# A change to a kernel

A Trainium2 kernel in raw Bass. Each change is traced through the code before it is run; then its result is given, and at the end why.

## The inputs

The reference program's inputs, by name, type and shape:

~~~text
L0_attn_hidden_states: float32 [4, 512, 256]
L0_attn_w_qkv: float32 [768, 256]
L0_attn_w_o: float32 [256, 256]
L0_ffn_Wg: float32 [256, 8]
L0_ffn_w1: float32 [8, 256, 1024]
L0_ffn_w2: float32 [8, 1024, 256]
~~~

## The kernel

This version passes the check below. Parts that the changes do not touch are left out, as marked.

~~~python
import itertools
from contextlib import ExitStack
import concourse.bass as bass
from concourse import mybir
F32 = mybir.dt.float32
F32R = mybir.dt.float32r
BF16 = mybir.dt.bfloat16
F16 = mybir.dt.float16
I32 = mybir.dt.int32
ALU = mybir.AluOpType
ACT = mybir.ActivationFunctionType
AX_X = mybir.AxisListType.X
P = 128
BATCH, SEQ, D = 4, 512, 256
TOK = BATCH * SEQ
T = TOK // P
DK = D // P
FF = 1024
FT = FF // P
E, K = 8, 2
CAP = -(-5 * TOK * K // (4 * E))
ST = CAP // P
LC = E * ST
# ... lines 24 to 28 left out
class Chain:
    def __init__(self, engine, semaphore):
        self.engine, self.semaphore, self.count = engine, semaphore, 0
    def __call__(self, *instructions):
        for instruction in instructions:
            self.count += 1
            instruction.then_inc(self.semaphore, 1)
        self.engine.wait_ge(self.semaphore, self.count)
class Constants:
    def __init__(self, nc, enter):
        def sb(name, shape, dtype=F32):
            return enter(nc.sbuf_tensor(name, shape, dtype))
        self.identity = sb("identity", [P, P])
        self.identity_bf = sb("identity_bf", [P, P], BF16)
        self.earlier = sb("earlier", [P, P], BF16)
        self.ones_wide = sb("ones_wide", [P, 2 * P], BF16)
# ... lines 45 to 55 stand in the diff
        self.hide_half_t = sb("hide_half_t", [P, 2, P], BF16)
        self.filled = enter(nc.semaphore("filled"))
        self.turn_ready = enter(nc.semaphore("turn_table_ready"))
        self.ready = enter(nc.semaphore("tables_ready"))
    def fill(self, pool):
        pool.memset(self.ones_wide[:], 1.0).then_inc(self.turn_ready, 1)
        pool.memset(self.identity[:], 0.0).then_inc(self.filled, 1)
        pool.wait_ge(self.filled, 1)
        pool.affine_select(self.identity[:], self.identity[:], [[-1, P]], ALU.not_equal, 1.0, base=0,
                           channel_multiplier=1).then_inc(self.turn_ready, 1)
        pool.memset(self.mean_of[:], 1.0 / D).then_inc(self.turn_ready, 1)
        for table, value in ((self.identity_bf, 0.0), (self.earlier, 1.0), (self.not_first, 1.0), (self.pick, 0.0),
# ... lines 68 to 79 stand in the diff
                           channel_multiplier=-1).then_inc(self.filled, 1)
        pool.affine_select(self.not_first[:], self.not_first[:], [[0, E], [1, T]], ALU.is_gt, 0.0, base=0,
                           channel_multiplier=0).then_inc(self.filled, 1)
# ... lines 83 to 89 stand in the diff
                                   channel_multiplier=1).then_inc(self.filled, 1)
                pool.affine_select(self.hide_half[rows, part, :], self.hide_half[rows, part, :], [[-1, P]], ALU.is_ge, NEG,
# ... lines 92 to 98 stand in the diff
        self.x, self.xn = x, xn
        self.stats = stats
        self.moments = moments
        self.variance = enter(nc.sbuf_tensor(f"{tag}_variance", [P, T], F32))
        self.minus_half = enter(nc.sbuf_tensor(f"{tag}_minus_half", [P, T], F32))
# ... lines 104 to 109 left out
    def statistics(self, v, chain, loaded, first, count):
        v.wait_ge(loaded, 16)
        for t in range(first, first + count):
            last = v.bn_stats(self.stats[:, t, :], self.x[:, t, :])
        chain(last)
        self.aggregate(v, first, count)
# ... lines 116 to 120 left out
    def inverses(self, pool, chain, counted):
# ... lines 122 to 133 left out
        pool.tensor_scalar(self.offset[:], scratch, -1.0, 0.0, ALU.mult, ALU.add).then_inc(self.has_offset, 1)
    def rows(self, act, first, count, normed):
# ... lines 136 to 139 left out
class Router:
    def __init__(self, nc, enter, tag):
        self.logits = enter(nc.sbuf_tensor(f"{tag}_logits", [P, T, E], F32))
# ... lines 143 to 147 left out
class AttentionWeights:
    def __init__(self, nc, enter):
# ... lines 150 to 152 left out
        self.loaded = enter(nc.semaphore("aw_loaded"))
        self.turned = enter(nc.semaphore("aw_turned"))
        self.hi_done = enter(nc.semaphore("aw_hi_done"))
    def load(self, sp, w_qkv, w_o):
        for i in range(4):
            rows = w_qkv[i * P:(i + 1) * P, :].rearrange("(a o d) c -> o d a c", a=4, o=2)
# ... lines 159 to 162 left out
    def part(self, tile, k):
        return tile[:, 8 * k:8 * k + 8, :].rearrange("p (n i) c -> p n (i c)", n=2)
def spin(pe, const, bank, count):
    for _ in range(count):
        pe.matmul(bank[:, 0:2 * P], const.ones, const.ones_wide[:], start=True, stop=True)
def row_tiles(rows, first, count):
    return rows[first * P:(first + count) * P, :].rearrange("(t p) c -> p t c", p=P)
def feed_forward(nc, const, tag, x, stats, router, first_w, x_rows, sum_rows, xn_rows, Wg, w1, w2, first_phase, rows_stored, aw=None, w_qkv=None,
                 w_o=None):
    with ExitStack() as stack:
        enter = stack.enter_context
        def sb(name, shape, dtype=F32, enter=enter):
            return enter(nc.sbuf_tensor(f"{tag}_{name}", shape, dtype))
        def sem(name):
            return enter(nc.semaphore(f"{tag}_{name}"))
# ... lines 178 to 192 left out
        with ExitStack() as early:
            def eb(name, shape, dtype=F32):
                return sb(name, shape, dtype, early.enter_context)
            xn = eb("xn", [P, T, D])
            if first_phase:
                x_t = eb("x_t", [P, DK, TOK])
# ... lines 199 to 202 left out
            logits = router.logits
# ... lines 204 to 209 left out
            exp_in = eb("exp_in", [P, T, E])
            exp_out = eb("exp_out", [P, T, E])
            shares = eb("shares", [P, T, E])
            taken = eb("taken", [P, E, T], BF16)
            running = eb("running", [P, E * T])
            before_bf = eb("before_bf", [P, E, T], BF16)
            product = eb("product", [P, K, T, E])
            start = eb("start", [P, K, T, E])
            over = eb("over", [P, K * T])
# ... lines 219 to 229 stand in the diff
        w1_lo.append(sb("w1_lo1", [P, DK, FF], F32R))
        w2_hi.append(sb("w2_hi1", [P, FT, D], F32R))
        w2_lo.append(sb("w2_lo1", [P, FT, D], F32R))
        ps_h = enter(nc.psum_tensor(f"{tag}_ps_h", [P, 2, 2, 512], F32))
        ps_o = enter(nc.psum_tensor(f"{tag}_ps_o", [P, 2, 512], F32))
# ... lines 235 to 256 stand in the diff
        h_made, h_hi_done, h_split = sem("h_made"), sem("h_hi_done"), sem("h_split")
        o_made, o_scaled = sem("o_made"), sem("o_scaled")
        added, listed, turn = sem("added"), sem("listed"), sem("turn")
        block = enter(nc.Block(no_gpsimd_drain=True))
# ... lines 261 to 265 left out
        def _(sp):
            def load_rows(c):
                sp.dma_start(x[:, c * CHUNK:(c + 1) * CHUNK, :], row_tiles(x_rows, c * CHUNK, CHUNK)).then_inc(x_loaded[c], 16)
            if first_phase:
                load_rows(0)
                sp.dma_start(wg[:], Wg.rearrange("(k p) e -> p k e", p=P)).then_inc(wg_loaded, 16)
                for c in range(1, T // CHUNK):
                    load_rows(c)
                sp.dma_start(w1_raw[:], w1[0].rearrange("(k p) f -> p k f", p=P)).then_inc(w1_loaded, 16)
            sp.dma_start(w2_raw[:], w2[0].rearrange("(f p) c -> p f c", p=P)).then_inc(w2_loaded, 16)
            if first_phase:
                aw.load(sp, w_qkv, w_o)
                for c in range(T // CHUNK):
                    sp.wait_ge(x_loaded[c], 16)
                    sp.dma_start(row_tiles(sum_rows, c * CHUNK, CHUNK), x[:, c * CHUNK:(c + 1) * CHUNK, :]).then_inc(x_copied, 16)
            for c in range(T // CHUNK):
                sp.wait_ge(normed[c], CHUNK)
                sp.dma_start(row_tiles(xn_rows, c * CHUNK, CHUNK)[:, :, 0:D], xn[:, c * CHUNK:(c + 1) * CHUNK, :]).then_inc(stored, 16)
# ... lines 284 to 288 left out
                sp.dma_start(w1_raw[:], w1[bass.ds(e, 1)].rearrange("o (k p) f -> p (o k) f", p=P)).then_inc(raw_loaded, 16)
                sp.dma_start(w2_raw[:], w2[bass.ds(e, 1)].rearrange("o (f p) c -> p (o f) c", p=P)).then_inc(raw_loaded, 16)
        @block.gpsimd
        def _(pool):
# ... lines 293 to 299 stand in the diff
            pool.wait_ge(below_ready, 1)
            pool.tensor_tensor(exp_in[:], below[:], norm.inverse[:].unsqueeze(2).broadcast_to([P, T, E]),
                               ALU.mult).then_inc(exp_asked, 1)
            pool.wait_ge(half_ready, 1)
            pool.tensor_tensor(shares[:], exp_out[:], taken[:].rearrange("p e t -> p t e"), ALU.mult).then_inc(shares_ready, 1)
            pool.wait_ge(shares_ready, 1)
            pool.tensor_tensor(shares[:], shares[:], best[:].unsqueeze(2).broadcast_to([P, T, E]), ALU.mult).then_inc(shares_ready, 1)
            pool.wait_ge(stored, 16 * (T // CHUNK + 1))
            if first_phase:
                pool.wait_ge(x_copied, 16 * (T // CHUNK))
# ... lines 310 to 323 left out
            def add_out(e, par):
                for s in range(ST):
                    pool.wait_ge(o_scaled, ST * e + s + 3)
                    pool.sem_inc(turn, 1)
                    pool.indirect_dma_start(sum_rows, bass.IndirectOffsetOnAxis(ap=add_now[par][:, s:s + 1], axis=0),
                                            scaled[par][:, s, :], None, bounds_check=last_row, oob_is_err=False,
                                            compute_op=ALU.add).then_inc(added, 16)
# ... lines 331 to 360 left out
        def _(act):
# ... lines 362 to 366 left out
            def rows(first, end):
# ... lines 368 to 432 left out
        def _(v):
# ... lines 434 to 440 left out
            def statistics(c):
                norm.statistics(v, chain, x_loaded[c], c * CHUNK, CHUNK)
# ... lines 443 to 461 left out
            scores = logits
            for k in range(K):
# ... lines 464 to 468 left out
                if k == 0:
                    chain(v.scalar_tensor_tensor(others[:], chosen[:, 0], NEG, logits[:], ALU.mult, ALU.add))
                    scores = others
# ... lines 472 to 484 left out
            v.tensor_tensor(product[:], chosen[:], ranks.unsqueeze(1).broadcast_to(all_pairs), ALU.mult).then_inc(chained, 1)
# ... lines 486 to 490 left out
            chain(v.tensor_scalar(tile_no[:], position[:], float(P), None, ALU.is_ge),
                  v.tensor_scalar(over[:], position[:], float(CAP), float(2 * LC), ALU.is_ge, ALU.mult),
                  v.tensor_scalar_mul(best[:], best[:], 0.5))
            v.sem_inc(half_ready, 1)
            chain(v.scalar_tensor_tensor(tile_no[:], position[:], float(2 * P), tile_no[:], ALU.is_ge, ALU.add),
                  v.tensor_tensor(column[:], column[:], over[:], ALU.add))
# ... lines 497 to 507 stand in the diff
            v.tensor_scalar(gather_index[:], ps_x[:, 1, 0:LC], -1.0, 0.0, ALU.add, ALU.max).then_inc(rows_listed, 1)
            chain(v.tensor_scalar(numbers[:], ps_x[:, 1, 0:LC], 0.5, float(FAR), ALU.is_lt, ALU.mult))
            chain(v.tensor_tensor(numbers[:], numbers[:], ps_x[:, 1, 0:LC], ALU.add))
            v.tensor_scalar_add(add_index[:], numbers[:], -1.0).then_inc(list_kept, 1)
            def split_x(e, par, b):
                s, n = XB[b]
                v.wait_ge(x_hi_done, len(XB) * e + b + 1)
                v.tensor_tensor(xt_lo[:, :, s * P:(s + n) * P],
                                ps_x[:, (par + b) % 2, :].rearrange("p (k c) -> p k c", k=DK)[:, :, 0:n * P],
# ... lines 517 to 547 left out
        def _(pe):
# ... lines 549 to 555 left out
            if first_phase:
                spin(pe, const, ps_x[:, 1, :], 16)
                for g in range(BATCH):
                    pe.wait_ge(x_loaded[g], 16)
                    for k in range(DK):
                        n = DK * g + k
                        if n >= 4:
                            pe.wait_ge(x_t_ready, n - 3)
# ... lines 564 to 566 left out
                        last.then_inc(turned, 1)
                    if g == 0:
                        spin(pe, const, ps_x[:, 1, :], 12)
                    if g == 1:
                        pe.wait_ge(wg_loaded, 16)
                        for k in range(DK):
                            last = pe.matmul(ps_x[:, 0, 0:E], const.mean_of[:], wg[:, k, :], start=(k == 0), stop=(k == DK - 1))
                        last.then_inc(gate_mean, 1)
                        spin(pe, const, ps_x[:, 1, :], 6)
                        pe.wait_ge(gate_centred, 1)
                    if g > 0:
                        last = wide_logits(g - 1)
                last.then_inc(logits_t_made, 1)
                pe.wait_ge(x_t_ready, DK * BATCH)
                for t in range(CHUNK):
                    at = (BATCH - 1) * SEQ + t * P
                    for k in range(DK):
                        last = pe.matmul(ps_x[:, 0, (t + 1) * E:(t + 2) * E], x_t[:, k, at:at + P], const.gate[:, k, :],
                                         start=(k == 0), stop=(k == DK - 1))
                last.then_inc(logits_made, 1)
                pe.wait_ge(logits_t_kept, 1)
                for j in range(CHUNK):
# ... lines 589 to 595 stand in the diff
                      start=False, stop=True).then_inc(positions_made, 1)
            if first_phase:
                pe.wait_ge(aw.loaded, 16 * 10)
                for k in range(DK):
                    for i in range(8):
# ... lines 601 to 613 stand in the diff
                    s0, n = XB[b]
                    pe.wait_ge(gathered[par][b], 16 * n * (i + 1))
                    pe.wait_ge(x_split, len(XB) * e + b + 1)
                    for k in range(DK):
                        for s in range(n):
                            at = k * 2 * P + s * P
                            last = pe.transpose(ps_x[:, (par + b) % 2, at:at + P],
                                                xg[par][:, s0 + s, k * P:(k + 1) * P], const.identity[:])
# ... lines 622 to 662 left out
def attention(nc, const, x, stats, router, first_w, x_rows, out_rows, aw, w1, rows_stored):
    HEADS, HD, STACK = 16, 16, 64
    QT = SEQ // P
    GROUP = 4
    UNITS = BATCH * HEADS // GROUP
    PER_BATCH = HEADS // GROUP
# ... lines 669 to 676 left out
    FIRST = -(PER_BATCH + 1)
    def batch_work(v):
        b, at = (v - FIRST) // PER_BATCH, (v - FIRST) % PER_BATCH
        if b >= BATCH:
            return []
        return [("rows", b)] if at == 0 else [("values_in", b)] if at == 2 else [("stacks", 2 * b + at // 2)]
    def step_plan(v):
        S = [[("scores", v + 2, n)] if 0 <= v + 2 < UNITS else [] for n in range(6)]
        N = [[("keys", v, i // 3, i % 3)] if 0 <= v < UNITS else [] for i in range(6)]
        work = batch_work(v)
        unit = v + 1 if 0 <= v + 1 < UNITS else None
        turns = [("turns", unit, head_turn(v))] if unit is not None or head_turn(v) else []
        outputs = [("outputs", v - 1, v - 2)] if 0 <= v - 1 < UNITS else []
# ... lines 690 to 697 stand in the diff
        if v == UNITS - 1:
            return N[0] + [("logits", 1)] + N[1] + N[2] + [("turn_x", 2)] + N[3] + outputs + N[4] + [("logits", 2)] + N[5]
        return (N[0] + S[0] + S[1] + N[1] + S[2] + N[2] + S[3] + N[3] + normal + turns + N[4] + S[4] + project +
                outputs + S[5] + work + N[5])
    def head_turn(v):
        if v >= PER_BATCH and v % 2 == 0:
# ... lines 704 to 710 stand in the diff
    PLAN += [("turns", None, (last, 0)), ("outputs", UNITS - 1, UNITS - 2), ("outputs", None, UNITS - 1),
             ("turns", None, (last, 1)), ("project", last), ("turn_x", last), ("logits", last)]
    FRONT_USERS = ("rows", "values_in", "stacks", "scores", "turns", "project", "turn_x", "logits")
    FRONT = [item for item in PLAN if item[0] in FRONT_USERS]
    KEYS = [item for item in PLAN if item[0] in ("keys", "outputs")]
    def by_scalar(item):
        what = item[0]
        return what in ("values_in", "keys", "turn_x") or (what in ("turns", "outputs") and item[1] is not None)
    def by_vector(item):
        what = item[0]
        return what in ("rows", "stacks", "scores", "project", "logits") or (what in ("turns", "outputs") and item[2] is not None
                                                                               and item[2] != -1)
    def counted(users, by):
        return list(itertools.accumulate(int(by(item)) for item in users))
    FRONT_A, FRONT_V = counted(FRONT, by_scalar), counted(FRONT, by_vector)
    KEYS_A, KEYS_V = counted(KEYS, by_scalar), counted(KEYS, by_vector)
    HI = [item for item in PLAN if item[0] in ("rows", "stacks") or (item[0] == "turns" and item[2] is not None)]
    FRONT_AT = {item: n for n, item in enumerate(FRONT)}
# ... lines 729 to 734 left out
    with ExitStack() as stack:
        enter = stack.enter_context
        def sb(name, shape, dtype=F32, enter=enter):
            return enter(nc.sbuf_tensor(f"at_{name}", shape, dtype))
        def sem(name):
            return enter(nc.semaphore(f"at_{name}"))
# ... lines 741 to 766 left out
        ps_front = enter(nc.psum_tensor("at_ps_front", [P, 4, 512], F32))
        ps_keys = enter(nc.psum_tensor("at_ps_keys", [P, 4, 512], F32))
        def front_banks(item):
            n = FRONT_AT[item] % 2
            return ps_front[:, 2 * n:2 * n + 2, :]
# ... lines 772 to 777 left out
        def flat(ap):
            return ap.rearrange("p a c -> p (a c)")
        x_loaded = [sem(f"x_loaded{c}") for c in range(BATCH)]
        front_made, front_a, front_v = sem("front_made"), sem("front_a"), sem("front_v")
        keys_made, keys_a, keys_v = sem("keys_made"), sem("keys_a"), sem("keys_v")
        hi_done, stack_in, max_in = sem("hi_done"), sem("stack_in"), sem("max_in")
        half_made, max_reset = sem("half_made"), sem("max_reset")
        minus_ready, cleared, rows_normed = sem("minus_ready"), sem("cleared"), sem("rows_normed")
        variance_ready, root_ready, normal_ready = sem("variance_ready"), sem("root_ready"), sem("normal_ready")
# ... lines 787 to 792 stand in the diff
        @block.sync
        def _(sp):
            def load_rows(g):
                sp.dma_start(x[:, QT * g:QT * (g + 1), :], row_tiles(x_rows, QT * g, QT)).then_inc(x_loaded[g], 16)
            for g in range(BATCH):
                load_rows(g)
            sp.dma_start(w1_raw, w1[0].rearrange("(k p) f -> p k f", p=P)).then_inc(w1_loaded, 16)
            def stacks(f):
                item = ("stacks", f)
                if f >= STACKS:
                    sp.wait_ge(keys_made, KEYS_AT[("keys", 2 * (f - STACKS) + 1, 1, 2)] + 1)
# ... lines 804 to 818 left out
                sp.wait_ge(front_v, FRONT_V[FRONT_AT[item]])
                place(q_stack, 2, pre_lo, 0)
                place(k_stack, 1, pre_lo, 1)
            def insert_max(v):
                sp.wait_ge(front_a, FRONT_A[FRONT_AT[TURNS_OF[v]]])
# ... lines 824 to 842 left out
        def _(pool):
# ... lines 844 to 852 left out
            def normalize(b):
                tiles = slice(QT * b, QT * (b + 1))
                r, s = inverse[:, tiles], scratch[:, tiles]
                pool.wait_ge(variance_ready, b + 1)
                if b == 0:
                    pool.wait_ge(ones_ready, 1)
                    pool.tensor_tensor(r, variance[:, tiles], minus_half[:, tiles], ALU.pow).then_inc(root_ready, 1)
                    return
                chain(pool.tensor_tensor(r, variance[:, tiles], minus_half[:, tiles], ALU.pow))
                chain(pool.tensor_tensor(s, r, r, ALU.mult))
                chain(pool.tensor_tensor(s, s, variance[:, tiles], ALU.mult))
                chain(pool.tensor_scalar(s, s, -0.5, 1.5, ALU.mult, ALU.add))
                chain(pool.tensor_tensor(r, r, s, ALU.mult))
                chain(pool.tensor_tensor(s, moments[:, tiles, 0], r, ALU.mult))
                chain(pool.tensor_scalar(offset[:, tiles], s, -1.0, 0.0, ALU.mult, ALU.add))
                pool.wait_ge(front_made, FRONT_AT[("rows", b - 1)] + 1)
                for j in range(QT):
                    t = QT * b + j
                    pool.tensor_scalar(xn[:, j, :], x[:, t, :], inverse[:, t:t + 1], offset[:, t:t + 1],
                                       ALU.mult, ALU.add).then_inc(rows_normed, 1)
            def clear(v, kt):
# ... lines 874 to 876 left out
                pool.affine_select(block_of, block_of, [[0, GROUP], [1, P]], ALU.is_ge, 0.0, base=0,
                                   channel_multiplier=-1).then_inc(cleared, 1)
# ... lines 879 to 891 left out
        def _(act):
            def halves(item, hi):
                act.wait_ge(half_made, HALF_AT[item] + 1)
                act.activation(hi[:, 0, :], front_banks(item)[:, 0, :], ACT.Copy).then_inc(hi_done, 1)
                act.wait_ge(front_made, FRONT_AT[item] + 1)
                act.activation(hi[:, 1, :], front_banks(item)[:, 1, :], ACT.Copy).then_inc(hi_done, 1)
            def rows(b):
                halves(("rows", b), xt[:, 0, :, :])
            def stacks(f):
# ... lines 901 to 903 left out
            def values_in(b):
# ... lines 905 to 907 left out
                act.wait_ge(front_made, FRONT_AT[item] + 1)
                act.activation(v_ones[b % 2][:].rearrange("p q h c -> p (q h) c")[:, :, 0:HD],
                               flat(front_banks(item)).rearrange("p (n c) -> p n c", c=HD), ACT.Copy).then_inc(front_a, 1)
            def turns(v, heads):
                item = ("turns", v, heads)
                act.wait_ge(front_made, FRONT_AT[item] + 1)
                banks = front_banks(item)
                if v is not None:
                    if v >= 2:
                        act.wait_ge(max_in, 16 * MAX_DMAS * (v - 1))
                    act.activation(max_t[v % 2][:], banks[0:8, 0, :], ACT.Copy).then_inc(front_a, 1)
                if heads is not None:
                    act.activation(heads_t_hi[:, heads[1], :], banks[:, 1, :], ACT.Copy).then_inc(hi_done, 1)
            def keys(v, p, j):
# ... lines 922 to 926 left out
            def outputs(v, before):
                item = ("outputs", v, before)
                if v is not None:
                    act.wait_ge(keys_made, KEYS_AT[item] + 1)
# ... lines 931 to 938 stand in the diff
                act.activation(first_w.hi[:], w1_raw, ACT.Copy).then_inc(w1_hi_done, 1)
            for item in PLAN:
                what, of = item[0], item[1:]
                if what in ("rows", "stacks", "values_in", "turns", "keys", "outputs", "turn_x", "weights"):
                    {"rows": rows, "stacks": stacks, "values_in": values_in, "turns": turns, "keys": keys,
                     "outputs": outputs, "turn_x": turn_x, "weights": weights}[what](*of)
        @block.vector
        def _(v_):
            chain = Chain(v_, chained)
            def low(item, to, hi):
                for half in range(2):
# ... lines 950 to 956 stand in the diff
                    last = v_.bn_stats(stats[:, t, :], x[:, t, :])
                chain(last)
                for t in range(QT * b, QT * (b + 1)):
# ... lines 960 to 966 stand in the diff
                    chain(v_.tensor_tensor(s, s, variance[:, tiles], ALU.mult))
                    chain(v_.tensor_scalar(s, s, -0.5, 1.5, ALU.mult, ALU.add))
                    chain(v_.tensor_tensor(r, r, s, ALU.mult))
                    for t in range(QT):
                        v_.tensor_scalar(xn[:, t, :], x[:, t, :], moments[:, t, 0:1], inverse[:, t:t + 1],
                                         ALU.subtract, ALU.mult).then_inc(normal_ready, 1)
            def rows(b):
                low(("rows", b), xt[:, 1, :, :], xt[:, 0, :, :])
            def stacks(f):
                if f > 0:
                    v_.wait_ge(stack_in, 16 * STACK_DMAS * f)
                low(("stacks", f), pre_lo, pre_hi)
            def scores(v, n):
                item = ("scores", v, n)
                qt, keys, pairs = score_shape(n)
                v_.wait_ge(front_made, FRONT_AT[item] + 1)
                banks = front_banks(item)[:, :, 0:len(pairs) * keys].rearrange("p o (a c) -> p o a c", c=keys)
                v_.reduce_max(maxima[v % 2][:, qt, :, pairs[0]:pairs[-1] + 1], banks, AX_X).then_inc(front_v, 1)
                if n == 5:
                    negate(v)
            def negate(v):
# ... lines 988 to 990 left out
                v_.wait_ge(front_v, FRONT_V[FRONT_AT[("scores", v, 5)]])
                chain(v_.tensor_scalar_mul(hi.bitcast(F32R), most, -1.0))
                v_.scalar_tensor_tensor(lo, most, -1.0, hi, ALU.mult, ALU.subtract).then_inc(minus_ready, 1)
            def turns(v, heads):
                if heads is not None:
                    item = ("turns", v, heads)
                    k = heads[1]
                    v_.wait_ge(hi_done, HI_DONE[item])
                    v_.tensor_tensor(heads_t_lo[:, k, :], front_banks(item)[:, 1, :], heads_t_hi[:, k, :].bitcast(F32),
                                     ALU.subtract).then_inc(front_v, 1)
            def outputs(after, v):
# ... lines 1002 to 1004 left out
                v_.wait_ge(keys_made, KEYS_AT[item] + 1)
                by_head = keys_banks(item)[:, 1, :].rearrange("p (q h c) -> p q h c", q=QT, h=GROUP)
                if KEYS_V[KEYS_AT[item]] > 1:
                    v_.wait_ge(keys_v, KEYS_V[KEYS_AT[item]] - 1)
                chain(v_.reciprocal(inverse_sum[:], by_head[:, :, :, HD]))
                g = v % PER_BATCH
                columns = heads_out[:, :, g * GROUP * HD:(g + 1) * GROUP * HD]
                v_.tensor_tensor(columns.rearrange("p q (h c) -> p q h c", h=GROUP), by_head[:, :, :, 0:HD],
                                 inverse_sum[:].unsqueeze(3).broadcast_to([P, QT, GROUP, HD]), ALU.mult).then_inc(keys_v, 1)
            def project(b):
# ... lines 1015 to 1021 stand in the diff
                    last = v_.bn_stats(stats[:, t, :], x[:, t, :])
                chain(last)
                for t in range(QT * b, QT * (b + 1)):
                    v_.bn_aggr(router.moments[:, t, :], stats[:, t, :])
            def logits(b):
                item = ("logits", b)
                v_.wait_ge(front_made, FRONT_AT[item] + 1)
                v_.tensor_copy(router.logits[:, QT * b:QT * (b + 1), :].rearrange("p t e -> p (t e)"),
                               front_banks(item)[:, 0, 0:QT * E]).then_inc(front_v, 1)
            def weights():
                v_.wait_ge(w1_hi_done, 1)
# ... lines 1033 to 1040 stand in the diff
            def claim_front(item):
                n = FRONT_AT[item]
                if n >= 2:
                    if FRONT_A[n - 2] > 0:
                        pe.wait_ge(front_a, FRONT_A[n - 2])
                    if FRONT_V[n - 2] > 0:
                        pe.wait_ge(front_v, FRONT_V[n - 2])
                return front_banks(item)
# ... lines 1049 to 1060 left out
            def rows(b):
                banks = claim_front(("rows", b))
                for k in range(DK):
                    for j in range(QT):
                        if k == 0:
                            if b == 0:
                                pe.wait_ge(normal_ready, j + 1)
                            else:
                                pe.wait_ge(rows_normed, QT * (b - 1) + j + 1)
                        last = pe.transpose(banks[:, k, j * P:(j + 1) * P], xn[:, j, k * P:(k + 1) * P], const.identity[:])
                    last.then_inc(half_made if k == 0 else front_made, 1)
            def stacks(f):
                hh = f % 2
                banks = claim_front(("stacks", f))
                pe.wait_ge(front_v, FRONT_V[FRONT_AT[("rows", f // 2)]])
# ... lines 1076 to 1081 left out
            def values_in(b):
                banks = claim_front(("values_in", b))
                for t in range(QT):
                    at = slice(t * P, (t + 1) * P)
# ... lines 1086 to 1091 left out
            def scores(v, n):
                qt, keys, pairs = score_shape(n)
# ... lines 1094 to 1098 left out
                banks = claim_front(("scores", v, n))
                for i, p in enumerate(pairs):
                    a = 2 * (v % 2) + p
                    for odd in range(2):
                        rows = slice(odd * STACK, (odd + 1) * STACK)
                        pe.matmul(banks[:, odd, i * keys:(i + 1) * keys], q_stack[f % STACKS][rows, a, qt * P:(qt + 1) * P],
                                  k_stack[f % STACKS][rows, a, 0:keys], start=(i == 0), stop=False)
                for part in range(2):
                    for odd in range(2):
                        rows = slice(odd * STACK, (odd + 1) * STACK)
# ... lines 1109 to 1113 left out
            def turns(v, heads):
                item = ("turns", v, heads)
                banks = claim_front(item)
# ... lines 1117 to 1128 left out
            def keys(v, p, j):
# ... lines 1130 to 1133 left out
                banks = claim_keys(item)
                at = 0
                for kt in KEY_STEPS[j]:
                    for odd in range(2):
                        rows = slice(odd * STACK, (odd + 1) * STACK)
# ... lines 1139 to 1142 left out
            def outputs(v, before):
                item = ("outputs", v, before)
                banks = claim_keys(item)
# ... lines 1146 to 1150 left out
                if v is not None:
                    b, g = v // PER_BATCH, v % PER_BATCH
                    pe.wait_ge(front_a, FRONT_A[FRONT_AT[("values_in", b)]])
                    for kt in range(QT):
                        pe.wait_ge(cleared, QT * v + kt + 1)
# ... lines 1156 to 1160 left out
            def project(b):
                item = ("project", b)
                banks = claim_front(item)
                pe.wait_ge(front_v, FRONT_V[max(n for n, i in enumerate(FRONT) if i[0] == "turns" and i[2] == (b, 1))])
                for t in range(QT):
                    at = slice(t * P, (t + 1) * P)
                    for k in range(DK):
                        hi, lo = (w[:, 8 * k + 6:8 * k + 8, :].rearrange("p a c -> p (a c)") for w in (w_hi, w_lo))
                        last = three(banks[:, t // 2, t % 2 * D:(t % 2 + 1) * D], (heads_t_hi[:, k, at], hi),
                                     (heads_t_hi[:, k, at], lo), (heads_t_lo[:, k, at], hi), first=(k == 0), end=(k == DK - 1))
# ... lines 1171 to 1196 stand in the diff
    after_first = nc.dram_tensor("after_first", (TOK, D), F32, kind="Internal").ap()
    normed_rows = nc.dram_tensor("normed_rows", (TOK, ROW), F32, kind="Internal").ap()
    with ExitStack() as stack:
        const = Constants(nc, stack.enter_context)
        x = stack.enter_context(nc.sbuf_tensor("x", [P, T, D], F32))
# ... lines 1202 to 1227 left out
~~~

## The check

Each version is built for the chip and then run in the instruction-level simulator with its race detector on. The run must end, and the outputs must be finite and agree with the reference within bounds. A version can fail by a data race, a semaphore race, a deadlock, NaN or inf, wrong values, a read of memory that it has not written, or a refusal by the build. The simulator fills memory that was never written with NaN and refuses most reads of bytes that still belong to an earlier tile.

## Change 1, to the kernel above

~~~diff
--- before.py
+++ after.py
@@ -45,11 +45,10 @@
         self.ones = self.ones_wide[:, 0:P]
         self.mean_of = sb("mean_of", [P, P])
         self.gate = sb("gate", [P, DK, E])
-        self.lane = sb("lane", [P, P], F16)
-        self.slot_tile = sb("slot_tile", [P, LC])
+        self.lane = sb("lane", [P, P, E], F16)
         self.rank = sb("rank", [P, E])
         self.first_tile = sb("first_tile", [P, E])
-        self.token1 = sb("token1", [P, K, T])
+        self.token1 = sb("token1", [P, K, T], F16)
         self.not_first = sb("not_first", [P, E, T])
         self.pick = sb("pick", [P, 2, P], BF16)
         self.hide_half = sb("hide_half", [P, 2, P], BF16)
@@ -68,12 +67,11 @@
                              (self.hide_half, 0.0), (self.hide_half_t, 0.0)):
             pool.memset(table[:], value).then_inc(self.filled, 1)
         small = dict(allow_small_or_imprecise_dtypes=True)
-        pool.iota(self.lane[:], [[1, P]], base=0, channel_multiplier=0, **small).then_inc(self.filled, 1)
-        pool.iota(self.slot_tile[:], [[1, LC]], base=0, channel_multiplier=0, **small).then_inc(self.filled, 1)
+        pool.iota(self.lane[:], [[1, P], [0, E]], base=0, channel_multiplier=0, **small).then_inc(self.filled, 1)
         pool.iota(self.rank[:], [[-1, E]], base=E, channel_multiplier=0, **small).then_inc(self.filled, 1)
         pool.iota(self.first_tile[:], [[ST, E]], base=0, channel_multiplier=0, **small).then_inc(self.filled, 1)
         pool.iota(self.token1[:], [[0, K], [P, T]], base=1, channel_multiplier=1, **small).then_inc(self.filled, 1)
-        pool.wait_ge(self.filled, 12)
+        pool.wait_ge(self.filled, 11)
         pool.affine_select(self.identity_bf[:], self.identity_bf[:], [[-1, P]], ALU.not_equal, 1.0, base=0,
                            channel_multiplier=1).then_inc(self.filled, 1)
         pool.affine_select(self.earlier[:], self.earlier[:], [[1, P]], ALU.is_gt, 0.0, base=0,
@@ -83,7 +81,7 @@
         HALF_ROWS = P // 2
         for half in range(2):
             rows = slice(half * HALF_ROWS, (half + 1) * HALF_ROWS)
-            pool.wait_ge(self.filled, 15 + 6 * half)
+            pool.wait_ge(self.filled, 14 + 6 * half)
             for part in range(2):
                 at = part * HALF_ROWS
                 pool.affine_select(self.pick[rows, part, :], self.pick[rows, part, :], [[-1, P]], ALU.not_equal, 1.0, base=at,
@@ -92,7 +90,7 @@
                                    base=at, channel_multiplier=1).then_inc(self.filled, 1)
                 pool.affine_select(self.hide_half_t[rows, part, :], self.hide_half_t[rows, part, :], [[1, P]], ALU.is_ge, NEG,
                                    base=-at, channel_multiplier=-1).then_inc(self.filled, 1)
-        pool.wait_ge(self.filled, 27)
+        pool.wait_ge(self.filled, 26)
         pool.sem_inc(self.ready, 1)
 class Norm:
     def __init__(self, nc, enter, enter_semaphore, tag, x, xn, stats, moments):
@@ -219,11 +217,13 @@
             position = eb("position", [P, K * T])
             column = eb("column", [P, K * T])
             tile_no = eb("tile_no", [P, K * T])
-            in_tile = eb("in_tile", [P, K * T])
+            in_tile = eb("in_tile", [P, K * T], F16)
+            tile_column = eb("tile_column", [P, K * T], F16)
             numbers = eb("numbers", [P, LC])
-            slots = eb("slots", [P, LC], F16)
-            of_tile = eb("of_tile", [P, K * T, LC], F16)
-            of_lane = eb("of_lane", [P, K * T, P], F16)
+            slots = eb("slots", [P, LC, K * T], F16)
+            of_tile = eb("of_tile", [P, LC, K * T], F16)
+            tokens_of = eb("tokens_of", [P, LC, K * T], F16)
+            of_lane = eb("of_lane", [P, K * T // E, P, E], F16)
         h_hi = sb("h_hi", [P, FT, CAP], F32R)
         h_lo = sb("h_lo", [P, FT, CAP], F32R)
         w1_hi.append(sb("w1_hi1", [P, DK, FF], F32R))
@@ -235,22 +235,25 @@
         ps_x = enter(nc.psum_tensor(f"{tag}_ps_x", [P, 2, 512], F32))
         XB = [(0, 2), (2, 2), (4, 1)]
         CHUNK = SEQ // P
-        x_loaded = [sem(f"x_loaded{c}") for c in range(T // CHUNK)]
-        wg_loaded, x_copied = sem("wg_loaded"), sem("x_copied")
+        def once(name):
+            return sem(name) if first_phase else None
+        x_loaded = [once(f"x_loaded{c}") for c in range(T // CHUNK)]
+        wg_loaded, x_copied = once("wg_loaded"), once("x_copied")
         normed, stored = [sem(f"normed{c}") for c in range(T // CHUNK)], sem("stored")
-        turned, x_t_ready = sem("turned"), sem("x_t_ready")
-        gate_mean, gate_centred = sem("gate_mean"), sem("gate_centred")
+        turned, x_t_ready = once("turned"), once("x_t_ready")
+        gate_mean, gate_centred = once("gate_mean"), once("gate_centred")
         half_ready, shares_ready, gated = sem("half_ready"), sem("shares_ready"), sem("gated")
         PARTS = 4
         PART = K * T // PARTS
-        logits_made, logits_t_made, logits_t_kept = sem("logits_made"), sem("logits_t_made"), sem("logits_t_kept")
-        wide_clear, slots_made = sem("wide_clear"), sem("slots_made")
+        logits_made, logits_t_made, logits_t_kept = once("logits_made"), once("logits_t_made"), once("logits_t_kept")
+        tokens_ready = sem("tokens_ready")
+        wide_clear, slots_made = once("wide_clear"), sem("slots_made")
         below_ready, exp_asked, exp_done = sem("below_ready"), sem("exp_asked"), sem("exp_done")
         taken_ready, positions_made = sem("taken_ready"), sem("positions_made")
         lane_ready, list_made, list_kept = sem("lane_ready"), sem("list_made"), sem("list_kept")
         rows_listed = sem("rows_listed")
         chained, pool_chained = sem("chained"), sem("pool_chained")
-        w1_loaded, w2_loaded = sem("w1_loaded"), sem("w2_loaded")
+        w1_loaded, w2_loaded = once("w1_loaded"), sem("w2_loaded")
         raw_loaded, w_hi_done, w_split = sem("raw_loaded"), sem("w_hi_done"), sem("w_split")
         staged, gathered, x_turned = sem("staged"), [[sem(f"gathered{i}_{b}") for b in range(3)] for i in range(2)], sem("x_turned")
         x_hi_done, x_split = sem("x_hi_done"), sem("x_split")
@@ -293,7 +296,8 @@
             if first_phase:
                 const.fill(pool)
                 pool.memset(wide_gate[:], 0.0).then_inc(wide_clear, 1)
-            pool.tensor_copy(slots[:], const.slot_tile[:]).then_inc(slots_made, 1)
+            pool.iota(slots[:], [[1, LC], [0, K * T]], base=0, channel_multiplier=0,
+                      allow_small_or_imprecise_dtypes=True).then_inc(slots_made, 1)
             norm.fill(pool)
             norm.inverses(pool, Chain(pool, pool_chained), first_phase)
             pool.wait_ge(norm.has_offset, 1)
@@ -497,11 +501,20 @@
             for a in range(3, ST):
                 chain(v.scalar_tensor_tensor(tile_no[:], position[:], float(a * P), tile_no[:], ALU.is_ge, ALU.add))
             chain(v.scalar_tensor_tensor(in_tile[:], tile_no[:], -float(P), position[:], ALU.mult, ALU.add),
-                  v.tensor_tensor(column[:], column[:], tile_no[:], ALU.add))
+                  v.tensor_tensor(tile_column[:], column[:], tile_no[:], ALU.add))
             token = const.token1[:].rearrange("p k t -> p (k t)")
-            for n in range(K * T):
-                v.tensor_scalar(of_tile[:, n, :], slots[:], column[:, n:n + 1], token[:, n:n + 1], ALU.is_equal, ALU.mult)
-                v.tensor_scalar(of_lane[:, n, :], const.lane[:], in_tile[:, n:n + 1], None, ALU.is_equal).then_inc(lane_ready, 1)
+            def lanes(h):
+                part = slice(h * PART, (h + 1) * PART)
+                v.tensor_tensor(of_lane[:, h], const.lane[:], in_tile[:, part].unsqueeze(1).broadcast_to([P, P, PART]),
+                                ALU.is_equal).then_inc(lane_ready, 1)
+            every = [P, LC, K * T]
+            v.tensor_tensor(of_tile[:], slots[:], tile_column[:].unsqueeze(1).broadcast_to(every), ALU.is_equal).then_inc(chained, 1)
+            chain.count += 1
+            lanes(0)
+            v.wait_ge(chained, chain.count)
+            v.tensor_tensor(tokens_of[:], of_tile[:], token.unsqueeze(1).broadcast_to(every), ALU.mult).then_inc(tokens_ready, 1)
+            for h in range(1, PARTS):
+                lanes(h)
             v.wait_ge(list_made, 1)
             for e in range(2):
                 v.tensor_scalar(gather_now[e][:], ps_x[:, 1, e * ST:(e + 1) * ST], -1.0, 0.0, ALU.add, ALU.max).then_inc(rows_listed, 1)
@@ -589,7 +602,7 @@
                     last = pe.transpose(ps_o[:, 1, j * P:j * P + 96], logits_t[0:96, j * P:(j + 1) * P], const.identity[0:96, 0:96])
                 last.then_inc(logits_made, 1)
             pe.wait_ge(const.ready, 1)
-            spin(pe, const, ps_x[:, 1, :], 40)
+            spin(pe, const, ps_x[:, 1, :], 50 if first_phase else 36)
             pe.wait_ge(taken_ready, 1)
             pe.matmul(ps_x[:, 0, 0:E * T], const.earlier[:], taken[:].rearrange("p e t -> p (e t)"), start=True, stop=False)
             pe.matmul(ps_x[:, 0, 0:E * T], const.ones, before_bf[:].rearrange("p e t -> p (e t)"),
@@ -601,13 +614,15 @@
                         last = pe.transpose(ps_h[:, k, i // 4, i % 4 * P:(i % 4 + 1) * P], aw.raw[:, i, k * P:(k + 1) * P],
                                             const.identity[:])
                     last.then_inc(aw.turned, 1)
+            spin(pe, const, ps_o[:, 0, :], 36 if first_phase else 40)
+            pe.wait_ge(tokens_ready, 1)
             for n in range(K * T):
-                pe.wait_ge(lane_ready, n + 1)
-                last = pe.matmul(ps_x[:, 1, 0:LC], of_lane[:, n, :], of_tile[:, n, :], start=(n == 0), stop=(n == K * T - 1))
-                if n % PART == PART - 1 and n < K * T - 1:
-                    spin(pe, const, ps_o[:, 0, :], 8)
+                if n % PART == 0:
+                    pe.wait_ge(lane_ready, n // PART + 1)
+                last = pe.matmul(ps_x[:, 1, 0:LC], of_lane[:, n // PART, :, n % PART], tokens_of[:, :, n], start=(n == 0),
+                                 stop=(n == K * T - 1))
             last.then_inc(list_made, 1)
-            spin(pe, const, ps_o[:, 0, :], 60)
+            spin(pe, const, ps_o[:, 0, :], 34)
             def turn_x(i, par, batches):
                 e = 2 * i + par
                 for b in batches:
@@ -690,8 +705,13 @@
         project = [("project", (v - 7) // PER_BATCH)] if v >= 7 and v % PER_BATCH == 3 and v < UNITS - 1 else []
         b = (v - FIRST + 1) // PER_BATCH
         normal = [("normalize", b)] if (v - FIRST + 1) % PER_BATCH == 0 and 0 < b < BATCH else []
-        if v < -1:
-            return work + sum(S, []) + normal
+        busy = [("spin", v, n) for n in range(6)]
+        if v < -2:
+            return work + [("statistics", v - FIRST + 1)] + busy[0:1]
+        if v == -2:
+            return work + [item for n in range(6) for item in S[n] + busy[n:n + 1]] + normal
+        if v == -1:
+            return [S[0][0], S[1][0], busy[1], S[2][0], busy[2], S[3][0], busy[3]] + turns + [S[4][0], busy[4], S[5][0], busy[5]] + work
         if v == UNITS - 2:
             return (N[0] + [("turn_x", 0)] + N[1] + turns + N[2] + [("logits", 0)] + N[3] + outputs + [("weights",)] + N[4] +
                     [("turn_x", 1)] + N[5] + [("project", BATCH - 2)])
@@ -704,7 +724,7 @@
             b, k = (v - PER_BATCH) // PER_BATCH, v % PER_BATCH // 2
             return (b, k) if v < UNITS else None
         return None
-    PLAN = [("normalize", 0)]
+    PLAN = [("statistics", 0), ("normalize", 0)]
     for v in range(FIRST, UNITS):
         PLAN += step_plan(v)
     last = BATCH - 1
@@ -787,6 +807,7 @@
         stacks_ready, ones_ready = sem("stacks_ready"), sem("ones_ready")
         chained, pool_chained, out_ready = sem("chained"), sem("pool_chained"), sem("out_ready")
         w1_loaded, w1_hi_done = sem("w1_loaded"), sem("w1_hi_done")
+        half_added, half_turned, half_kept = sem("half_added"), sem("half_turned"), sem("half_kept")
         w1_raw = aw.raw[:].rearrange("p (k a) c -> p k (a c)", k=DK)
         x_t = xn[:].rearrange("p (k a) c -> p k (a c)", k=DK)
         block = enter(nc.Block())
@@ -931,8 +952,13 @@
                     act.activation(o_t[v % 2][:], keys_banks(item)[:, 0, :], ACT.Copy).then_inc(keys_a, 1)
             def turn_x(b):
                 item = ("turn_x", b)
+                half = SEQ // 2
+                act.wait_ge(half_turned, b + 1)
+                act.activation(x_t[:, :, 0:half], front_banks(item)[:, 0, :].rearrange("p (k c) -> p k c", k=DK),
+                               ACT.Copy).then_inc(half_kept, 1)
                 act.wait_ge(front_made, FRONT_AT[item] + 1)
-                act.activation(x_t, front_banks(item), ACT.Copy).then_inc(front_a, 1)
+                act.activation(x_t[:, :, half:], front_banks(item)[:, 1, :].rearrange("p (k c) -> p k c", k=DK),
+                               ACT.Copy).then_inc(front_a, 1)
             def weights():
                 act.wait_ge(w1_loaded, 16)
                 act.wait_ge(keys_made, KEYS_AT[("keys", 2 * (TILES - 3) + 1, 1, 2)] + 1)
@@ -950,7 +976,7 @@
                     v_.wait_ge(hi_done, HI_DONE[item] - 1 + half)
                     last = v_.tensor_tensor(to[:, half, :], front_banks(item)[:, half, :], hi[:, half, :].bitcast(F32), ALU.subtract)
                 last.then_inc(front_v, 1)
-            def normalize(b):
+            def statistics(b):
                 tiles = slice(QT * b, QT * (b + 1))
                 v_.wait_ge(x_loaded[b], 16)
                 for t in range(QT * b, QT * (b + 1)):
@@ -960,7 +986,9 @@
                     last = v_.bn_aggr(moments[:, t, :], stats[:, t, :])
                 chain(last)
                 v_.tensor_scalar_add(variance[:, tiles], moments[:, tiles, 1], EPS).then_inc(variance_ready, 1)
+            def normalize(b):
                 if b == 0:
+                    tiles = slice(0, QT)
                     r, s = inverse[:, tiles], scratch[:, tiles]
                     v_.wait_ge(root_ready, 1)
                     chain(v_.tensor_tensor(s, r, r, ALU.mult))
@@ -1015,7 +1043,10 @@
                 item = ("project", b)
                 tiles = slice(QT * b, QT * (b + 1))
                 v_.wait_ge(front_made, FRONT_AT[item] + 1)
-                v_.tensor_tensor(flat(x[:, tiles, :]), flat(front_banks(item)), flat(x[:, tiles, :]), ALU.add).then_inc(front_v, 1)
+                for half, signal in enumerate((half_added, front_v)):
+                    rows_of = slice(QT * b + 2 * half, QT * b + 2 * half + 2)
+                    v_.tensor_tensor(flat(x[:, rows_of, :]), front_banks(item)[:, half, :], flat(x[:, rows_of, :]),
+                                     ALU.add).then_inc(signal, 1)
                 v_.wait_ge(front_v, FRONT_V[FRONT_AT[item]])
                 v_.sem_inc(out_ready, 1)
                 for t in range(QT * b, QT * (b + 1)):
@@ -1033,8 +1064,8 @@
                 v_.tensor_tensor(first_w.lo[:], w1_raw, first_w.hi[:].bitcast(F32), ALU.subtract)
             for item in PLAN:
                 what, of = item[0], item[1:]
-                if what in ("normalize", "rows", "stacks", "scores", "turns", "outputs", "project", "logits", "weights"):
-                    {"normalize": normalize, "rows": rows, "stacks": stacks, "scores": scores, "turns": turns,
+                if what in ("statistics", "normalize", "rows", "stacks", "scores", "turns", "outputs", "project", "logits", "weights"):
+                    {"statistics": statistics, "normalize": normalize, "rows": rows, "stacks": stacks, "scores": scores, "turns": turns,
                      "outputs": outputs, "project": project, "logits": logits, "weights": weights}[what](*of)
         @block.tensor
         def _(pe):
@@ -1171,26 +1202,34 @@
                 last.then_inc(front_made, 1)
             def turn_x(b):
                 banks = claim_front(("turn_x", b))
-                pe.wait_ge(out_ready, b + 1)
-                for k in range(DK):
-                    for j in range(QT):
-                        last = pe.transpose(banks[:, k, j * P:(j + 1) * P], x[:, QT * b + j, k * P:(k + 1) * P], const.identity[:])
+                pe.wait_ge(half_added, b + 1)
+                for j in range(QT):
+                    if j == 2:
+                        last.then_inc(half_turned, 1)
+                        pe.wait_ge(front_v, FRONT_V[FRONT_AT[("project", b)]])
+                    for k in range(DK):
+                        at = (2 * k + j % 2) * P
+                        last = pe.transpose(banks[:, j // 2, at:at + P], x[:, QT * b + j, k * P:(k + 1) * P], const.identity[:])
                 last.then_inc(front_made, 1)
             def logits(b):
                 banks = claim_front(("logits", b))
-                pe.wait_ge(front_a, FRONT_A[FRONT_AT[("turn_x", b)]])
+                pe.wait_ge(half_kept, b + 1)
                 for t in range(QT):
+                    if t == 2:
+                        pe.wait_ge(front_a, FRONT_A[FRONT_AT[("turn_x", b)]])
                     for k in range(DK):
                         last = pe.matmul(banks[:, 0, t * E:(t + 1) * E], x_t[:, k, t * P:(t + 1) * P], const.gate[:, k, :],
                                          start=(k == 0), stop=(k == DK - 1))
                 last.then_inc(front_made, 1)
+            def filler(v, n):
+                spin(pe, const, ps_keys[:, 0, :], 14 if v == FIRST else 4)
             pe.wait_ge(const.ready, 1)
-            spin(pe, const, ps_keys[:, 0, :], 70)
+            spin(pe, const, ps_keys[:, 0, :], 80)
             for item in PLAN:
                 what, of = item[0], item[1:]
-                if what not in ("normalize", "weights"):
+                if what not in ("statistics", "normalize", "weights"):
                     {"rows": rows, "stacks": stacks, "values_in": values_in, "scores": scores, "turns": turns,
-                     "keys": keys, "outputs": outputs, "project": project, "turn_x": turn_x, "logits": logits}[what](*of)
+                     "keys": keys, "outputs": outputs, "project": project, "spin": filler, "turn_x": turn_x, "logits": logits}[what](*of)
 def macaron_kernel(nc, hidden, w_qkv, w_o, Wg, w1, w2, out):
     x_rows = hidden.rearrange("b s c -> (b s) c")
     out_rows = out.rearrange("b s c -> (b s) c")
~~~

### Trace

1. The diff, hunk by hunk.
- Constants: `lane` becomes [128,128,8] F16, `slot_tile` goes, `token1` becomes F16; `filled` waits 12→11, 15→14, 27→26.
- `early` buffers: `in_tile`, `tile_column` F16; `slots`, `of_tile`, `tokens_of` [P,40,32] F16; `of_lane` [P,4,128,8].
- `once` gives None semaphores in phase two; new `tokens_ready`.
- Pool: `slots` by iota, `slots_made`.
- Vector: 64 `tensor_scalar` become six `tensor_tensor`; `chained`, `lane_ready`, `tokens_ready`.
- PE: spin counts, a new spin on `ps_o[:,0]`, strided operands into `ps_x[:,1]`.
- Attention plan: "statistics" and "spin" items.
- `half_added`, `half_turned`, `half_kept`; `turn_x`, `project`, `logits` split in halves; `filler` writes `ps_keys[:,0]`.

2. `filled` counts. One (identity) + 6 memsets + 4 iotas = 11. Three selects give 14. Six per half give 20 and 26. The waits 14, 20 and 26 match.

3. Shapes and values. T=16, K·T=32, CAP=640, ST=5, LC=40, PART=8=E, so `of_lane[:, h]` is [P,128,8] like `lane`. `token1` runs to 1+127+1920=2048, and fp16 holds every integer up to 2048. `tile_column` is at most about 35+80+4. `in_tile` is below 128 for kept pairs; for overflow pairs `over` moves the column past 39, so the row of `tokens_of` is zero. The matmul operands step 8 and 32 elements along the partition, F16 in SBUF, output 40 fp32 columns.

4. Space. Old `slots`+`of_tile`+`of_lane`+`in_tile` = 80+2560+8192+128 = 10960 B. New: 3×2560+8192+64+64 = 16000 B, so `early` grows 5040 B. Constants: +1792−160−64 = +1568 B. The total cannot be formed, as the large buffers are left out. `h_hi` and the others are allocated after `early` closes and reuse its bytes. `x`, `xn`, `x_t`, weights and staging make a tight budget plausible, so this stays an open risk.

5. Semaphores. `once` drops 14 in phase two. The printed uses of `wg_loaded`, `w1_loaded`, `x_copied`, `turned`, `gate_*`, `logits_*` and `wide_clear` sit under `if first_phase`, and so do those of `x_loaded` but for the bodies of `load_rows`, whose calls sit there, and of `statistics`. The calls of `statistics` and the other waiters on Scalar and Vector are left out.

6. Vector list. `chain(in_tile, tile_column)` waits for both. The `of_tile` instruction increments `chained`, `chain.count += 1`, and `v.wait_ge(chained, chain.count)` stands before `tokens_of` reads it. `lanes(0)` uses `lane_ready`, so the count on `chained` stays in step. PE waits `tokens_ready` 1, then `lane_ready` 1,2,3,4 at n=0,8,16,24; four increments exist. The wait on `slots_made` is in omitted lines; the increment count is still 1.

7. Does `slots`, now 2560 B at a shifted address, overwrite live bytes in phase two? It is an `early` buffer written by Pool at block start.

8. New spin on `ps_o[:,0]`. In phase one the transposed logits sit in `ps_o[:,1]`, another bank. PE has already waited `taken_ready`, which follows the routing reads of the logits. The removed in-loop spins wrote the same bank and carried no waits. Bank 0's other users are left out.

9. Plan. FIRST=−5. v=−5: rows 0, statistics 1, spin. v=−4: `at`=1, stacks 0, statistics 2. v=−3: values_in 0, statistics 3. The old `normal` is empty there: b=(v+6)//4 with (v+6)%4==0 first holds at v=−2, b=1, which keeps `normal`. v=−1: b=1, at=0, work is rows 1; `turns` is ("turns",0,None). How the old general branch ordered v=−1: N, normal, project and outputs empty, giving S0..S3, turns, S4, S5, work. The order is unchanged.

10. Early statistics. `variance_ready` reaches 1..4 in Vector order, and Pool waits b+1 before reading tiles b. Can different increments meet a wait? Each increment comes from one Vector instruction in a FIFO queue, and wait b+1 needs the first b+1 of them. `stats`, `moments` and `variance` are per tile, so the batches are disjoint. Pool's `xn` write still waits `front_made` for rows b−1. `project` rewrites `stats[:, t]` later; `chain(last)` after `bn_aggr` completed the earlier reads.

11. `filler` on `ps_keys[:,0]`. All spins fall at v ≤ −1, before the first keys item at v=0; outputs need v ≥ 1. The Trainium skill, "TensorE: Matmul & The Clock Gate", states that matmuls start and end in program order, so the first keys matmul follows them. No reader of `ps_keys` is active yet. Spins touch no front bank between the score groups.

12. `project` halves. PE wrote tile t to bank t//2, so half 0 is tiles 0–1 in bank 0. Both adds follow `wait_ge(front_made, …)`. `front_v` still rises once per item. `v_.wait_ge(front_v, …)` precedes `bn_stats` and `out_ready`. Does the wait cover the half-0 write, which signals `half_added`? The half-1 add sits later in the same FIFO queue and writes after it; "PSUM — Partial Sum Buffer" gives the VectorE queue as strict FIFO. A detector that demands a semaphore on the very instruction would object; the code's `chain(last)` after a `bn_stats` loop rests on the last instruction's count in the same way.

13. `turn_x` on PE. Projects occur in order 0 (v=7), 1 (v=11), 2 (end of v=14), 3, so `half_added` b+1 names project b. Final plan: project 3 at FRONT n, turn_x 3 at n+1, the other bank pair, so early transposes do not meet Vector's read of bank 1 of project. `claim_front` frees the n−1 user. At v=14 FRONT runs turn_x 0, turns, logits 0, turn_x 1, project 2; v=15 runs logits 1, turn_x 2, logits 2. Tiles j=2,3 wait for `front_v` of project b.

14. Layout. `at=(2k+j%2)·128` in bank j//2 gives (k, c) with c=256. Scalar copies bank 0 to `x_t[:,:,0:256]` and bank 1 to `256:`, so token j·128 lands at column j·128. Scalar reads bank 0 while PE writes bank 1: different banks.

15. Overwrite of `x_t`. Half 0 of turn_x b+1 is written after `half_turned` b+2. logits 0 precedes turn_x 1 on PE, logits 1 precedes turn_x 2, logits 2 precedes turn_x 3, so that increment completes after those matmuls. `x_t` aliases `xn`, last read by rows 3 at v=7, long before on PE; Pool's last write was waited for there.

16. Freeing and `logits`. `front_a` fires on the second copy, after the first in Scalar's FIFO. `logits` reads columns t·128: t=0,1 after `half_kept` b+1, t=2,3 after `front_a`. Are its banks those of turn_x? logits 0 is two items after turn_x 0 and logits 1 two after turn_x 1, where `claim_front` waits `front_a` in full. logits 2 and 3 directly follow and take the other pair. Each `start=(k==0)` group finishes before the next opens. No wait forms a cycle.

17. Weighing. No printed line gives a certain fault. The open risks are the SBUF growth of about 6.6 KB and None semaphores in omitted lines, both refusals at build. The riskiest new access is PE reading `x` tiles 0–1 while Vector still adds half 1, closed by `pe.wait_ge(half_added, b + 1)` and the `front_v` wait at j=2. The forecast is a pass.

Verdict before the run: it passes the check (chance of passing: 66 in 100).

### Result

The version passed the check. It also gave the right result on a Trainium2 chip.

## Why change 1 passed

A near version failed with a data race:

~~~text
PsumBankConflict: PSUM bank conflict (core 0): Activation READ(at_ps_front) and the earlier PE WRITE(at_ps_front) both use PSUM bank 2, partitions 0-31, and nothing orders them: the earlier instruction is PE instruction #3747 and engine Activation is only synchronized with PE instructions through #3744.
Prior Instruction I-6340 :  PE Matmult out=[dt.float32@at_ps_front_set+1408:[[2048, 128], [1, 128]]] in=[dt.float32@identity_set:[[128, 128], [1, 128]], dt.float32@x_set+768:[[4096, 128], [1, 128]]] start_tensor_calc=True stop_tensor_calc=True is_transpose=True tile_size=(128, 128) tile_position=(0, 0) 
[cut]
~~~

From that version to this one (the hunks that bear on the fault; 2 others are left out):

~~~diff
--- before.py
+++ after.py
@@ -953,7 +955,9 @@
                 half = SEQ // 2
                 act.wait_ge(half_turned, b + 1)
-                act.activation(x_t[:, :, 0:half], front_banks(item)[:, :, 0:half], ACT.Copy).then_inc(half_kept, 1)
+                act.activation(x_t[:, :, 0:half], front_banks(item)[:, 0, :].rearrange("p (k c) -> p k c", k=DK),
+                               ACT.Copy).then_inc(half_kept, 1)
                 act.wait_ge(front_made, FRONT_AT[item] + 1)
-                act.activation(x_t[:, :, half:], front_banks(item)[:, :, half:], ACT.Copy).then_inc(front_a, 1)
+                act.activation(x_t[:, :, half:], front_banks(item)[:, 1, :].rearrange("p (k c) -> p k c", k=DK),
+                               ACT.Copy).then_inc(front_a, 1)
             def weights():
                 act.wait_ge(w1_loaded, 16)
@@ -1205,5 +1209,6 @@
                         pe.wait_ge(front_v, FRONT_V[FRONT_AT[("project", b)]])
                     for k in range(DK):
-                        last = pe.transpose(banks[:, k, j * P:(j + 1) * P], x[:, QT * b + j, k * P:(k + 1) * P], const.identity[:])
+                        at = (2 * k + j % 2) * P
+                        last = pe.transpose(banks[:, j // 2, at:at + P], x[:, QT * b + j, k * P:(k + 1) * P], const.identity[:])
                 last.then_inc(front_made, 1)
             def logits(b):
~~~

The most fragile place is `turn_x` split in halves: ScalarE copies the first half out of `ps_front` after `act.wait_ge(half_turned, b + 1)`, while TensorE still transposes tiles j=2,3.

In the near version the transposes wrote `banks[:, k, j * P:(j + 1) * P]`, so each tile went into both banks of the pair, and the first copy read `front_banks(item)[:, :, 0:half]`, also both banks. The message shows a PE transpose at `at_ps_front_set+1408` = 2×512 + 3×128: bank 2, k=0, j=3, reading `x_set+768`, tile 3. It names that write as #3747, with Activation synchronized only through #3744, which fits `half_turned` on the j=1, k=1 transpose. The reader is likely the first copy of turn_x 0. The columns were disjoint, but the Trainium skill, "PSUM — Partial Sum Buffer", states that two engines on one bank and quadrant collide even at different addresses. The message agrees.

This version writes `banks[:, j // 2, at:at + P]` with `at = (2 * k + j % 2) * P`. Tiles 0–1 fill the first bank and tiles 2–3 the second. The early copy reads `[:, 0, :]` alone, and the copy of `[:, 1, :]` waits for `front_made`. The near version on a chip: not run.

The trace in hindsight. Step 14 decided it: one bank per half, with ScalarE reading the first bank while PE writes the second. Step 13 supplied the waits on `x`.

Step 15 is right in "last read by rows 3 at v=7". With FIRST = −5, `batch_work(7)` gives b=3, at=0, so PE reads `xn` there, as stated; the step holds on recount. Step 5 is false in "drops 14": `once` covers 15 semaphores, namely four `x_loaded`, `wg_loaded`, `x_copied`, `turned`, `x_t_ready`, `gate_mean`, `gate_centred`, three `logits_*`, `wide_clear` and `w1_loaded`. Nothing in the forecast rested on that count.

Steps 4, 5, 6, 7 and 8 rested on left-out lines. The result settles them for the check: the SBUF growth fits, no None semaphore is used in phase two, and no race was reported on `slots` or the `ps_o` spin. It also settles step 12's doubt about `front_v` covering the half-0 add.

To carry over. When a PSUM evacuation is split so that ScalarE starts on one half while TensorE still writes the other, check that the halves lie in different banks or quadrants, not merely in different columns. Work out the bank of every write issued after the semaphore that releases the early read.
